# A change to a kernel

A Trainium2 kernel in raw Bass. Each change is traced through the code before it is run; then its result is given, and at the end why.

## The inputs

From the reference program:

~~~python
kernel_name = 'mk_sandwich_d1_jaxref_r8_15763e'
_drawn_inputs = setup_inputs
def setup_inputs(seed: int=0):
    np.random.seed(seed)
    _w = jnp.asarray
    def _L0_attn_setup():
        import jax, jax.numpy as jnp
        import numpy as np
        import math
        B, S, D = (4, 256, 128)
        H = 16
        HD = D // H
        DL = 32
        LAMBDA_DECAY = 0.01
        key = jax.random.key(seed)
        ks = jax.random.split(key, 8)
        sc = lambda fan_in: 1.0 / math.sqrt(fan_in)
        return {'x': jax.random.normal(ks[0], (B, S, D), dtype=jnp.float32), 'W_q': jax.random.normal(ks[1], (D, D), dtype=jnp.float32) * sc(D), 'W_k': jax.random.normal(ks[2], (D, D), dtype=jnp.float32) * sc(D), 'W_v': jax.random.normal(ks[3], (D, D), dtype=jnp.float32) * sc(D), 'W_o': jax.random.normal(ks[4], (D, D), dtype=jnp.float32) * sc(D), 'W_down_kv': jax.random.normal(ks[5], (D, DL), dtype=jnp.float32) * sc(D), 'W_up_k': jax.random.normal(ks[6], (DL, D), dtype=jnp.float32) * sc(DL), 'W_up_v': jax.random.normal(ks[7], (DL, D), dtype=jnp.float32) * sc(DL)}
    _L0_attn_in = _L0_attn_setup()
    def _L0_ffn_setup():
        import jax, jax.numpy as jnp
        import numpy as np
        DIM = 128
        HIDDEN = 384
        SCALE = 1.0 / 127.0
        def _dequant(w_int, dtype):
            return w_int.astype(dtype) * jnp.asarray(SCALE, dtype)
        key = jax.random.key(seed)
        k_x, k_g, k_u, k_d = jax.random.split(key, 4)
        x = jax.random.normal(k_x, (4, 256, DIM), dtype=jnp.float32)
        w_gate = jax.random.randint(k_g, (HIDDEN, DIM), -127, 128, dtype=jnp.int32)
        w_up = jax.random.randint(k_u, (HIDDEN, DIM), -127, 128, dtype=jnp.int32)
        w_down = jax.random.randint(k_d, (DIM, HIDDEN), -127, 128, dtype=jnp.int32)
        return {'x': x, 'w_gate': w_gate, 'w_up': w_up, 'w_down': w_down}
    _L0_ffn_in = _L0_ffn_setup()
    _d = {'L0_attn_x': _L0_attn_in['x'], 'L0_attn_W_q': _L0_attn_in['W_q'], 'L0_attn_W_k': _L0_attn_in['W_k'], 'L0_attn_W_v': _L0_attn_in['W_v'], 'L0_attn_W_o': _L0_attn_in['W_o'], 'L0_attn_W_down_kv': _L0_attn_in['W_down_kv'], 'L0_attn_W_up_k': _L0_attn_in['W_up_k'], 'L0_attn_W_up_v': _L0_attn_in['W_up_v'], 'L0_ffn_w_gate': _L0_ffn_in['w_gate'], 'L0_ffn_w_up': _L0_ffn_in['w_up'], 'L0_ffn_w_down': _L0_ffn_in['w_down']}
    _x0 = _d['L0_attn_x']
    _d['L0_attn_x'] = jax.random.normal(jax.random.fold_in(jax.random.key(seed), 1), (8, 512, 128), dtype=_x0.dtype)
    del _x0
    return _d
def setup_inputs(seed=0):
    import zlib
    import numpy as np
    out = dict(_drawn_inputs(seed))
    spreads = {}
    factors = {}
    for name, (base, spread) in spreads.items():
        noise = np.random.default_rng([zlib.crc32(name.encode()), seed]).standard_normal(out[name].shape)
        drawn = base * np.exp(spread * noise) if base else spread * noise
        out[name] = jnp.asarray(drawn.astype(out[name].dtype))
    for name, factor in factors.items():
        out[name] = (out[name] * factor).astype(out[name].dtype)
    return out
~~~

## The kernel

This version passes the check below. Parts that the changes do not touch are left out, as marked.

~~~python
from contextlib import ExitStack
import concourse.bass as bass
from concourse import mybir
F32 = mybir.dt.float32
BF16 = mybir.dt.bfloat16
I32 = mybir.dt.int32
ALU = mybir.AluOpType
ACT = mybir.ActivationFunctionType
B, S, D = 8, 512, 128
H, HD, DL = 16, 8, 32
HID = 384
P = 128
T = S // P
J = HID // P
HG = 4
NG = H // HG
SLOTS = 2 * T * NG
GS = SLOTS // NG
DECAY = 0.01
SCORE_SCALE = 1.0 / float(D) ** 0.5
DEQUANT = 1.0 / 127.0
EPS = 1e-5
Q_PART = (0, 0, 0, 1, 1, 2)
K_PART = (0, 1, 2, 0, 1, 0)
ROWS = HD * len(Q_PART)
MAX_ROW = 2 * ROWS
ALL_ROWS = MAX_ROW + 3
TWO_ONES = 0x3F803F80
QA, QB, KA, KB = range(4)
PRE = ((0, "xT", 0), (1, "q", 0), (3, "k", 0), (7, "v", 0), (27.5, "maxT", 4))
ATT = ((3.5, "maxT", 1), (11.5, "maxT", 2), (19.5, "maxT", 3), (9, "oT", 0), (18, "oT", 1), (26, "oT", 2))
POST = ((2, "oT", 3), (4, "aT", 0), (5, "y", 0), (13, "x1T", 0), (14, "gate", 0), (15, "gate", 1), (17, "up", 0),
        (19, "gate", 2), (21, "up", 1), (23, "up", 2),
        (24, "down", 0), (25, "down", 1), (27, "down", 2), (29, "down", 3))
SPLIT_STEPS = ((("form", 0), 2), (("form", 1), 4), (("rest", 0), 5), (("rest", 1), 7), (("third", 0), 9), (("third", 1), 10))
LEAD = 12
MAX_TILES = 2
def started(n):
    return max(n, 0) if isinstance(n, int) else n
def runs(p):
    if not isinstance(p, int):
        return True, True, True
    return 0 <= p + 1 < B, 0 <= p < B, p >= 1
def normalises(p):
    return not isinstance(p, int) or p + 2 < B
def jobs(p):
    pre, att, post = runs(p)
    return sorted(((PRE if pre else ()) + (ATT if att else ()) + (POST if post else ())), key=lambda job: job[0])
def jobs_of(p, n):
    return [(kind, i) for slot, kind, i in jobs(p) if slot == n]
def job_number(p, kind, i=0):
    def whole(n):
        return min(n, B) if isinstance(n, int) else n
    before = len(PRE) * whole(p + 1) + len(ATT) * started(p) + len(POST) * started(p - 1)
    return before + [(k, m) for _, k, m in jobs(p)].index((kind, i)) + 1
def max_tiles(p, n):
    g, first = (n + LEAD) // GS, (n + LEAD) % GS * MAX_TILES
    pre, att, _ = runs(p)
    if not (pre if g >= NG else att):
        return g, ()
    return g, range(first, first + MAX_TILES)
def wait(eng, sem, n):
    if isinstance(n, int) and n <= 0:
        return
    eng.wait_ge(sem, n)
def sandwich(nc, x, w_q, w_k, w_v, w_o, w_dkv, w_uk, w_uv, w_gate, w_up, w_down, out):
    with ExitStack() as ctx:
        def sb(name, shape, dt=F32):
            return ctx.enter_context(nc.sbuf_tensor(name, shape, dt))
        def psum(name, shape):
            return ctx.enter_context(nc.psum_tensor(name, shape, F32))
        def sem(name):
            return ctx.enter_context(nc.semaphore(name))
        spill = nc.dram_tensor("qk_parts", (4, 3, P, S), BF16, kind="Internal").ap()
        score = psum("score", [P, 2, 2, S])
        rowscore = psum("rowscore", [P, 2, S])
        o_acc = psum("o_acc", [P, S])
        work = psum("work", [P, S])
        q_op = [sb(f"q_op{i}", [P, H, S], BF16) for i in range(2)]
        ka_op = [sb(f"ka_op{i}", [P, H, S], BF16) for i in range(2)]
# ... lines 81 to 84 left out
        parts = sb("parts", [P, 3, 4, S], BF16)
        qk = sb("qk", [P, 2, S])
        x_in = sb("x_in", [P, T, D])
        x_res = sb("x_res", [P, T, D])
# ... lines 89 to 92 left out
        yn = sb("yn", [P, T, D])
        x1 = sb("x1", [P, T, D])
        x1n, x1n_t = x_res, xn_t
        gates = sb("gates", [P, 2, S])
        th = sb("th", [P, 2, S])
        attn_t = th[:, 0]
        hid = sb("hid", [P, J, S])
# ... lines 100 to 105 left out
        moments = [sb(f"moments{i}", [P, T, 2]) for i in range(4)]
        rstd = [sb(f"rstd{i}", [P, T]) for i in range(4)]
# ... lines 108 to 125 left out
        wffn = sb("wffn", [P, 3, J, P])
        x_tiles = x.rearrange("b (t p) d -> b p t d", p=P)
        out_tiles = out.rearrange("b (t p) d -> b p t d", p=P)
        x_loaded, xres_loaded, stored = sem("x_loaded"), sem("xres_loaded"), sem("stored")
        kv_loaded = sem("kv_loaded")
        w_loaded, spilled, operands_in, max_in = sem("w_loaded"), sem("spilled"), sem("operands_in"), sem("max_in")
        ident_ready, ages_ready, distances_ready = sem("ident_ready"), sem("ages_ready"), sem("distances_ready")
        grow_ready, distances_cut, fix_ready = sem("grow_ready"), sem("distances_cut"), sem("fix_ready")
        dequantised, sum_ready = sem("dequantised"), sem("sum_ready")
# ... lines 135 to 138 left out
        job_done, job_read = sem("job_done"), sem("job_read")
# ... lines 140 to 142 left out
        scales_ready = [sem(f"scales_ready_{n}") for n in ("x", "y", "x1", "f")]
        normed = [sem(f"normed_{n}") for n in ("x", "y", "x1", "f")]
        tanh_ready, product_ready, silu_ready = sem("tanh_ready"), sem("product_ready"), sem("silu_ready")
        ln_step = [sem(f"ln_step_{n}") for n in ("x", "y", "x1", "f")]
        x1_ready = sem("x1_ready")
        out_ready = sem("out_ready")
        rowscore_ready, rowscore_used = sem("rowscore_ready"), sem("rowscore_used")
# ... lines 150 to 153 left out
        passed = {e: sem(f"passed_{e}") for e in ("sp", "dve", "pool")}
        def wait_alone(eng, name, awaited, n):
            if isinstance(n, int):
                wait(eng, awaited, n)
            else:
                eng.wait_ge(awaited, n).then_inc(passed[name], 1)
        DMAS_IN = 4 * 3
        block = ctx.enter_context(nc.Block())
        def over_phases(phase):
            def engine(eng):
                for p in (-1, 0, 1):
                    phase(eng, p, p % 2)
                with eng.Fori(0, (B - 4) // 2) as i:
                    phase(eng, i * 2 + 2, 0)
                    phase(eng, i * 2 + 3, 1)
                for p in (B - 2, B - 1, B):
                    phase(eng, p, p % 2)
            return engine
        def batch_of(dram, b):
            return dram[bass.ds(b, 1)].rearrange("a p t d -> p (a t) d")
        def zero_rows(ops, op, i):
            ops.memset(op[i][0:MAX_ROW].rearrange("p h t -> p (h t)").bitcast(F32), 0.0).then_inc(op_zeroed[i], 1)
        def split(eng, ops, j, step, half):
            f = slice(2 * half, 2 * half + 2)
            if step == "form":
                eng.wait_ge(job_read, job_number(j - 1, "k" if half else "q"))
                wait(eng, part3_ready, 2 * j)
                ops.tensor_tensor(forms[:, f, :], qk[:, half:half + 1, :].broadcast_to([P, 2, S]),
                                  grow[:, half:half + 2, :], ALU.mult).then_inc(form_ready, 1)
            elif step == "rest":
                eng.wait_ge(part1_ready, 2 * j + half + 1)
                ops.tensor_tensor(forms[:, f, :], forms[:, f, :], parts[:, 0, f, :], ALU.subtract).then_inc(rest1_ready, 1)
            else:
                eng.wait_ge(part2_ready, 2 * j + half + 1)
                ops.tensor_tensor(parts[:, 2, f, :], forms[:, f, :], parts[:, 1, f, :], ALU.subtract).then_inc(part3_ready, 1)
        def sync_phase(sp, p, par):
# ... lines 190 to 192 left out
            def maxima_in(gg):
                op, g = (q_op[par] if gg < NG else q_op[nxt]), gg % NG
                wait_alone(sp, "sp", neg3_ready, NG * p + gg + 1)
                for c in range(3):
                    sp.dma_start(op[MAX_ROW + c:MAX_ROW + c + 1, g * HG:(g + 1) * HG, :]
                                 .rearrange("p h (q t) -> p (h q) t", q=T), neg_max[:, c, :]).then_inc(max_in, 16)
            if post:
                wait_alone(sp, "sp", job_done, job_number(p - 1, "x1T") if not isinstance(p, int) or p > 1 else 0)
                sp.dma_start(x_res[:], batch_of(x_tiles, p - 1)).then_inc(xres_loaded, 16)
            if normalises(p):
                wait_alone(sp, "sp", normed[0], 2 * (j + 1))
                sp.dma_start(x_in[:], batch_of(x_tiles, j + 1)).then_inc(x_loaded, 16)
            if pre:
                wait_alone(sp, "sp", operands_in, 16 * DMAS_IN * j)
            def parts_out(half):
                wait_alone(sp, "sp", part3_ready, 2 * j + half + 1)
                for form in (2 * half, 2 * half + 1):
                    sp.dma_start(spill[form].rearrange("c p t -> p c t"), parts[:, :, form, :]).then_inc(spilled, 16)
            def parts_in(half):
                wait_alone(sp, "sp", spilled, 64 * (j + 1) if att else 32 * (half + 1))
                for form in (2 * half, 2 * half + 1):
                    op = (q_op, q_op, ka_op, kb_op)[form][nxt]
                    row = ROWS if form in (QB, KB) else 0
                    for n in (3, 2, 1):
                        if form in (KA, KB):
                            src = spill[form, 0:n].rearrange("c (d h) t -> (c d) (h t)", d=HD)
                        else:
                            src = spill[form, 3 - n:4 - n].rearrange("c (d h) t -> c d (h t)", d=HD) \
                                .broadcast_to([n, HD, H * S])
                        sp.dma_start(op[row:row + n * HD].rearrange("p h t -> p (h t)"), src).then_inc(operands_in, 16)
                        row += n * HD
            if pre and not att:
                parts_out(0)
                parts_in(0)
                parts_out(1)
                sp.wait_ge(op_zeroed[nxt], 2)
                parts_in(1)
            if att:
                maxima_in(1)
            if pre and att:
# ... lines 233 to 236 left out
            if pre and att:
                wait_alone(sp, "sp", shifted, SLOTS * (j - 1))
                if isinstance(p, int) and p == 0:
                    sp.wait_ge(op_zeroed[nxt], 2)
                parts_in(0)
                parts_in(1)
            if att:
                maxima_in(3)
            if pre:
                maxima_in(4)
        @block.sync
        def _(sp):
            sync_phase(sp, -2, 0)
            for dst, src in ((wkv[:, 0, :], w_k), (wkv[:, 1, :], w_v), (wd_sb[:], w_dkv), (wup[:, 0, :], w_uk),
                             (wup[:, 1, :], w_uv), (wq_raw, w_q)):
                sp.dma_start(dst, src).then_inc(kv_loaded, 16)
            for dst, src in ((w_int[0], w_gate.rearrange("(j p) d -> p j d", p=P)),
                             (w_int[1], w_up.rearrange("(j p) d -> p j d", p=P)),
                             (w_int[2], w_down.rearrange("d (j p) -> d j p", p=P)), (wo_sb[:], w_o)):
                sp.dma_start(dst, src).then_inc(w_loaded, 16)
            sp.wait_ge(ones_set, 1)
            for op in ka_op + kb_op:
                sp.dma_start(op[MAX_ROW:ALL_ROWS], ones[:, None, :].broadcast_to([3, H, S])).then_inc(op_ones, 16)
            over_phases(sync_phase)(sp)
            sp.wait_ge(stored, 16 * B)
            sp.wait_ge(spilled, 16 * 4 * B)
        def pe_phase(pe, p, par):
            pre, att, post = runs(p)
            j, nxt = p + 1, 1 - par
            def scores(n):
                g, kt, pair = n // GS, n % GS // 2, n % 2
                if n == 0:
                    pe.wait_ge(operands_in, 16 * DMAS_IN * (p + 1))
                if n % GS == 0:
                    pe.wait_ge(max_in, 16 * 3 * (p * NG + g + 1))
                wait(pe, exp_done, SLOTS * p + n - 1)
                for i in range(2):
                    h = g * HG + 2 * pair + i
                    keys = slice(P * kt, P * kt + P)
                    bank = score[:, n % 2, i, :]
                    if kt < T - 1:
                        pe.matmul(bank[:, P * kt + P:S], ka_op[par][0:ALL_ROWS, h, keys],
                                  q_op[par][0:ALL_ROWS, h, P * kt + P:S], start=True, stop=True, skip_group_check=True)
                    if kt > 0:
                        pe.matmul(bank[:, 0:P * kt], kb_op[par][0:ALL_ROWS, h, keys],
                                  q_op[par][0:ALL_ROWS, h, 0:P * kt], start=True, stop=True, skip_group_check=True)
                    mm = pe.matmul(bank[:, keys], ka_op[par][0:MAX_ROW, h, keys], q_op[par][0:MAX_ROW, h, keys],
                                   start=True, stop=False, skip_group_check=True)
                mm.then_inc(score_ready, 1)
            def shift(n):
# ... lines 287 to 289 left out
                for i in range(2):
                    h = g * HG + 2 * pair + i
                    mm = pe.matmul(score[:, n % 2, i, keys], ka_op[par][MAX_ROW:ALL_ROWS, h, keys],
                                   q_op[par][MAX_ROW:ALL_ROWS, h, keys], start=False, stop=True, skip_group_check=True)
                mm.then_inc(shifted, 1)
            def row_scores(n):
                gg, tiles = max_tiles(p, n)
                side, g = (par if gg < NG else nxt), gg % NG
                for i in tiles:
                    if i == 0 and g == 0:
                        pe.wait_ge(operands_in, 16 * DMAS_IN * (j + 1))
                    wait(pe, rowscore_used, (NG * p + gg) * HG * T + i - 1)
                    h, qt = g * HG + i // T, i % T
                    pe.matmul(rowscore[:, i % 2, :], q_op[side][0:MAX_ROW, h, P * qt:P * qt + P],
                              ka_op[side][0:MAX_ROW, h, :], start=True, stop=True).then_inc(rowscore_ready, 1)
            def weighted(n):
                g, kt = n // GS, n % GS // 2
                pe.wait_ge(exp_done, SLOTS * p + n + 2)
                if kt == 0:
                    wait(pe, o_copied, NG * p + g)
                for i in range(HG):
                    mm = pe.matmul(o_acc[32 * i:32 * i + 32, :], v_op[par][:, kt, g * HG + i, :],
                                   probs[:, (n + i // 2) % 4, i % 2, :], start=kt == 0, stop=kt == T - 1)
                mm.then_inc(pv_done, 1)
            def weighted_last():
                if not post:
# ... lines 316 to 321 left out
            def turn_weights():
                for m in range(3):
                    pe.wait_ge(dequantised, m + 1)
                    for k in range(J):
                        mm = pe.transpose(score[:, 1, m, P * k:P * k + P] if m < 2 else o_acc[:, P * k:P * k + P],
                                          w_raw[:, m, P * k:P * k + P], ident[:])
                    mm.then_inc(turned, 1)
            def turn(src):
                for t in range(T):
                    mm = pe.transpose(work[:, P * t:P * t + P], src(t), ident[:])
                return mm
            def job(kind, i):
                wait(pe, job_read, job_number(p, kind, i) - 1)
                if kind == "xT":
                    pe.wait_ge(normed[0], 2 * (j + 1))
                    mm = turn(lambda t: xn[:, t, :])
                elif kind in "qk":
# ... lines 339 to 356 left out
                elif kind == "x1T":
                    pe.wait_ge(normed[2], 2 * p)
                    mm = turn(lambda t: x1n[:, t, :])
                elif kind in ("gate", "up"):
                    mm = pe.matmul(work[:], wffn[:, 0 if kind == "gate" else 1, i, :], x1n_t[:], start=True, stop=True)
                else:
                    for k in range(J):
                        mm = pe.matmul(work[:, 0:P], hid[:, k, P * i:P * i + P], wffn[:, 2, k, :],
                                       start=k == 0, stop=k == J - 1)
                mm.then_inc(job_done, 1)
            if isinstance(p, int) and p == 0:
                pe.wait_ge(op_ones, 16 * 4)
# ... lines 369 to 390 left out
        def _(pe):
            pe.wait_ge(ident_ready, 1)
            pe.wait_ge(sum_ready, 1)
            pe.transpose(score[:, 0, 0, 0:D], wkv[:, 0, :], ident[:]).then_inc(fold_done, 1)
            pe.wait_ge(fold_copied, 1)
            pe.matmul(score[0:DL, 0, 1, 0:D], wd_sb[:], wkv_sum_t[:], start=True, stop=True).then_inc(fold_done, 1)
            pe.wait_ge(fold_copied, 2)
            for i in range(2):
                mm = pe.matmul(score[:, 0, 0, D * i:D * i + D], lat_t[:], wup[:, i, :], start=True, stop=True)
            mm.then_inc(fold_done, 1)
            pe.wait_ge(fold_copied, 4)
            over_phases(pe_phase)(pe)
        def act_phase(act, p, par):
            pre, att, post = runs(p)
            j, nxt = p + 1, 1 - par
            def norm_apply(src, dst, which, b, half):
                if half == 0:
                    act.wait_ge(scales_ready[which], b + 1)
                for t in (2 * half, 2 * half + 1):
                    ins = nc.scalar.activation(dst[:, t, :], src[:, t, :], ACT.Identity,
                                               scale=rstd[which][:, t:t + 1], bias=mean_off[which][:, t:t + 1])
                ins.then_inc(normed[which], 1)
            def first_part(half):
                f = slice(2 * half, 2 * half + 2)
                act.wait_ge(form_ready, 2 * j + half + 1)
                wait(act, spilled, 64 * j)
                nc.scalar.copy(parts[:, 0, f, :], forms[:, f, :]).then_inc(part1_ready, 1)
            def second_part(half):
                f = slice(2 * half, 2 * half + 2)
                act.wait_ge(rest1_ready, 2 * j + half + 1)
                nc.scalar.copy(parts[:, 1, f, :], forms[:, f, :]).then_inc(part2_ready, 1)
            for n in range(SLOTS):
                if att:
                    act.wait_ge(shifted, SLOTS * p + n + 1)
                    wait(act, pv_done, SLOTS // 2 * p + n // 2 - 1)
                    nc.scalar.activation(probs[:, n % 4], score[:, n % 2], ACT.Exp,
                                         scale=SCORE_SCALE).then_inc(exp_done, 1)
                if (post and n == 0) or (att and n and n % GS == 0):
                    act.wait_ge(pv_done, SLOTS // 2 * p + n // 2)
                    wait(act, job_done, job_number(p, "oT", n // GS - 2) if n > GS else job_number(p, "oT", 3) if n and post
                         else job_number(p - 1, "oT", 2) if post else 0)
                    nc.scalar.copy(o_sb[:], o_acc[:]).then_inc(o_copied, 1)
                for kind, i in jobs_of(p, n):
                    if kind in ("maxT", "oT", "up"):
                        continue
                    act.wait_ge(job_done, job_number(p, kind, i))
                    if kind == "xT":
                        nc.scalar.copy(xn_t[:], work[:]).then_inc(job_read, 1)
                    elif kind in ("q", "k"):
                        nc.scalar.copy(qk[:, 0 if kind == "q" else 1, :], work[:]).then_inc(job_read, 1)
                    elif kind == "v":
                        wait(act, pv_done, SLOTS // 2 * (j - 1))
                        act.wait_ge(v_set, 1 + nxt)
                        nc.scalar.copy(v_op[nxt][:, :, :, 0:HD],
                                       work[:].rearrange("p (t h d) -> p t h d", t=T, h=H)).then_inc(job_read, 1)
                    elif kind == "aT":
                        nc.scalar.copy(attn_t, work[:]).then_inc(job_read, 1)
                    elif kind == "y":
                        wait(act, out_ready, p - 1)
                        nc.scalar.copy(yn[:].rearrange("p t d -> p (t d)"), work[:]).then_inc(job_read, 1)
                    elif kind == "x1T":
                        nc.scalar.copy(x1n_t[:], work[:]).then_inc(job_read, 1)
                    elif kind == "gate":
                        nc.scalar.copy(gates[:, i % 2], work[:]).then_inc(job_read, 1)
                        act.wait_ge(job_read, job_number(p, kind, i))
                        nc.scalar.activation(th[:, i % 2], gates[:, i % 2], ACT.Tanh, scale=0.5).then_inc(tanh_ready, 1)
                    elif kind == "down":
                        if i == 0:
                            act.wait_ge(x1_ready, p)
                        nc.scalar.copy(yn[:, i, :], work[:, 0:P]).then_inc(job_read, 1)
                if pre:
                    if n == 3:
                        first_part(0)
                    elif n == 5:
                        first_part(1)
# ... lines 466 to 469 left out
                if pre and not att and n == 10:
                    act.wait_ge(distances_cut, 2)
                    nc.scalar.activation(fix_row[:], fix_row[:], ACT.Exp, scale=2 * DECAY)
                    nc.scalar.activation(fix_key[:], fix_key[:], ACT.Exp, scale=2 * DECAY).then_inc(fix_ready, 1)
                    for m in range(3):
                        act.wait_ge(turned, m + 1)
                        src = score[:, 1, m, 0:HID] if m < 2 else o_acc[:, 0:HID]
                        nc.scalar.copy(wffn[:, m], src.rearrange("p (j q) -> p j q", j=J)).then_inc(turned_copied, 1)
                if normalises(p):
                    if n in (14, 16):
                        norm_apply(x_in, xn, 0, j + 1, (n - 14) // 2)
                if post:
                    if n in (7, 8):
                        norm_apply(yn, yn, 1, p - 1, n - 7)
                    elif n in (11, 12):
                        norm_apply(x1, x1n, 2, p - 1, n - 11)
                    elif n == 31:
                        norm_apply(yn, yn, 3, p - 1, 0)
                        norm_apply(yn, yn, 3, p - 1, 1)
        @block.scalar
        def _(act):
            act.wait_ge(ages_ready, 1)
            nc.scalar.activation(grow[:, 0, :], grow[:, 0, :], ACT.Exp, scale=-DECAY)
            nc.scalar.activation(grow[:, 2, :], grow[:, 2, :], ACT.Exp, scale=-DECAY)
            nc.scalar.activation(grow[:, 1, :], grow[:, 1, :], ACT.Exp, scale=DECAY).then_inc(grow_ready, 1)
            act.wait_ge(fold_done, 1)
            nc.scalar.copy(wkv_sum_t[:], score[:, 0, 0, 0:D]).then_inc(fold_copied, 1)
            act.wait_ge(fold_done, 2)
            nc.scalar.copy(lat_t[:], score[0:DL, 0, 1, 0:D]).then_inc(fold_copied, 1)
            act_phase(act, -2, 0)
            act.wait_ge(kv_loaded, 16 * 6)
            nc.scalar.copy(wq_sb[:].rearrange("p (d h) -> p h d", h=H),
                           wq_raw.rearrange("p (h d) -> p h d", h=H)).then_inc(fold_copied, 1)
            act.wait_ge(fold_done, 3)
            nc.scalar.copy(wkv_full[:, 0, :].rearrange("p (d h) -> p h d", h=H),
                           score[:, 0, 0, 0:D].rearrange("p (h d) -> p h d", h=H))
            nc.scalar.copy(wkv_full[:, 1, :], score[:, 0, 0, D:2 * D]).then_inc(fold_copied, 1)
            over_phases(act_phase)(act)
        def dve_phase(dve, p, par):
            pre, att, post = runs(p)
            j = p + 1
            def norm_sums(src, which, tiles=range(T)):
                for t in tiles:
                    ins = nc.vector.bn_stats(stats[which][:, t, :], src[:, t, :])
                if t == T - 1:
                    ins.then_inc(ln_step[which], 1)
            def norm_moments(which, b):
                step, st, mo = ln_step[which], stats[which], moments[which]
                wait_alone(dve, "dve", step, 3 * b + 1)
                for t in range(T):
                    ins = nc.vector.bn_aggr(mo[:, t, :], st[:, t, :])
                ins.then_inc(step, 1)
                dve.wait_ge(step, 3 * b + 2)
                nc.vector.tensor_scalar(mean_off[which][:], mo[:, :, 0], -1.0, None, ALU.mult)
                nc.vector.tensor_scalar(rstd[which][:], mo[:, :, 1], EPS, None, ALU.add).then_inc(step, 1)
            def fix(n):
                kt = n % GS // 2
                dve.wait_ge(score_ready, SLOTS * p + n + 1)
                block_ = score[:, n % 2, :, P * kt:P * kt + P]
                nc.vector.tensor_tensor(block_, block_, fix_key[:, None, :].broadcast_to([P, 2, P]),
                                        ALU.mult).then_inc(fixed, 1)
            def maximum(n, half):
                gg, tiles = max_tiles(p, n)
                for i in tiles[half:half + 1]:
                    wait_alone(dve, "dve", rowscore_ready, (NG * p + gg) * HG * T + i + 1)
                    first = P * (T - 1 - i % T)
                    nc.vector.tensor_tensor_reduce(out=max_junk[:, i % 2, :], in0=rowscore[:, i % 2, :],
                                                   in1=fix_row[:, first:first + S], scale=1.0, scalar=-3.0e38,
                                                   op0=ALU.mult, op1=ALU.max,
                                                   accum_out=row_max[:, gg % 2, i:i + 1]).then_inc(rowscore_used, 1)
            def heads_out(g, done_groups):
                sums = work[:].rearrange("p (t i c) -> p t i c", t=T, i=HG)
                nc.vector.reciprocal(den[:], sums[:, :, :, HD]).then_inc(den_ready, 1)
                dve.wait_ge(den_ready, done_groups + 1)
                dst = attn[:, :, g * HG * HD:(g + 1) * HG * HD].rearrange("p t (i d) -> p t i d", i=HG)
                nc.vector.tensor_tensor(dst, sums[:, :, :, 0:HD], den[:, :, :, None].broadcast_to([P, T, HG, HD]),
                                        ALU.mult).then_inc(job_read, 1)
            def split_maxima(n):
                for kind, i in jobs_of(p, n - .5):
                    mg = NG * p + i
                    raw = work[0:HG * T, 0:P]
                    dve.wait_ge(job_done, job_number(p, kind, i))
                    wait(dve, max_in, 48 * mg)
                    nc.vector.tensor_scalar(neg_max[:, 0, :], raw, -1.0, None, ALU.mult).then_inc(neg1_ready, 1)
                    dve.wait_ge(neg1_ready, mg + 1)
                    nc.vector.scalar_tensor_tensor(out=max_rest[:], in0=raw, scalar=-1.0, in1=neg_max[:, 0, :],
                                                   op0=ALU.mult, op1=ALU.subtract).then_inc(job_read, 1)
            for n in range(SLOTS):
                if att:
                    fix(n)
                if jobs_of(p, n):
                    split_maxima(n)
                if pre and not att:
                    for step, slot in SPLIT_STEPS:
                        if slot == n:
                            split(dve, nc.vector, j, *step)
                    if n == 11:
                        dve.wait_ge(fix_ready, 1)
                maximum(n, 0)
                if not jobs_of(p, n):
                    split_maxima(n)
                if post and n == 6:
                    dve.wait_ge(job_read, job_number(p, "y"))
                    norm_sums(yn, 1)
                if normalises(p) and n == 8:
                    dve.wait_ge(x_loaded, 16 * (j + 2))
                    norm_sums(x_in, 0)
                if post and n == 10:
                    dve.wait_ge(x1_ready, p)
                    norm_sums(x1, 2)
                if post and n > 0:
                    for kind, i in jobs_of(p, n - 1):
                        if kind == "down":
                            dve.wait_ge(job_read, job_number(p, "down", i))
                            norm_sums(yn, 3, (i,))
                maximum(n, 1)
                if normalises(p) and n == 8:
                    norm_moments(0, j + 1)
                if post and n in (6, 10, 30):
                    norm_moments({6: 1, 10: 2, 30: 3}[n], p - 1)
                for kind, i in jobs_of(p, n):
                    number = job_number(p, kind, i)
                    if kind == "oT":
                        dve.wait_ge(job_done, number)
                        heads_out(i, NG * (p - 1 if i == 3 else p) + i)
                    elif kind == "up":
                        dve.wait_ge(silu_ready, J * (p - 1) + i + 1)
                        dve.wait_ge(job_done, number)
                        nc.vector.tensor_tensor(hid[:, i, :], th[:, i % 2], work[:], ALU.mult).then_inc(job_read, 1)
        @block.vector
        def _(dve):
            nc.vector.memset(ones[:].bitcast(I32), TWO_ONES).then_inc(ones_set, 1)
            dve.wait_ge(kv_loaded, 16 * 6)
            nc.vector.tensor_tensor(wkv[:, 0, :], wkv[:, 0, :], wkv[:, 1, :], ALU.add).then_inc(sum_ready, 1)
            dve_phase(dve, -2, 0)
            zero_rows(nc.vector, ka_op, 0)
            dve.wait_ge(w_loaded, 16 * 4)
            for m in range(3):
                nc.vector.tensor_scalar(w_raw[:, m, :].rearrange("p (j d) -> p j d", j=J), w_int[m], DEQUANT,
                                        0.5 if m == 2 else 1.0, ALU.mult, ALU.mult).then_inc(dequantised, 1)
            dve.wait_ge(distances_ready, 2)
            nc.vector.tensor_scalar(fix_row[:], fix_row[:], 0.0, None, ALU.min).then_inc(distances_cut, 1)
            nc.vector.tensor_scalar(fix_key[:], fix_key[:], 0.0, None, ALU.min).then_inc(distances_cut, 1)
            dve.wait_ge(grow_ready, 1)
            over_phases(dve_phase)(dve)
        def pool_phase(pool, p, par):
            pre, att, post = runs(p)
            j = p + 1
            def inverse_root(which, b):
                pool.wait_ge(ln_step[which], 3 * b + 3)
                nc.gpsimd.tensor_tensor(rstd[which][:], rstd[which][:], minus_half[:], ALU.pow).then_inc(root_ready[which], 1)
                pool.wait_ge(root_ready[which], b + 1)
                nc.gpsimd.tensor_tensor(mean_off[which][:], mean_off[which][:], rstd[which][:],
                                        ALU.mult).then_inc(scales_ready[which], 1)
            for n in range(SLOTS):
                for kind, i in jobs_of(p, n - .5):
                    mg = NG * p + i
                    wait_alone(pool, "pool", job_read, job_number(p, kind, i))
                    nc.gpsimd.tensor_copy(neg_max[:, 1, :], max_rest[:]).then_inc(neg2_ready, 1)
                    pool.wait_ge(neg2_ready, mg + 1)
                    nc.gpsimd.tensor_tensor(neg_max[:, 2, :], max_rest[:], neg_max[:, 1, :],
                                            ALU.subtract).then_inc(neg3_ready, 1)
                for kind, i in jobs_of(p, n - 1):
                    if kind == "gate":
                        pool.wait_ge(tanh_ready, J * (p - 1) + i + 1)
                        nc.gpsimd.tensor_tensor(th[:, i % 2], th[:, i % 2], gates[:, i % 2], ALU.mult).then_inc(product_ready, 1)
                        pool.wait_ge(product_ready, J * (p - 1) + i + 1)
                        nc.gpsimd.tensor_tensor(th[:, i % 2], th[:, i % 2], gates[:, i % 2], ALU.add).then_inc(silu_ready, 1)
                if pre and att:
                    for step, slot in SPLIT_STEPS:
                        if slot == n and step[0] != "third":
                            split(pool, nc.gpsimd, j, *step)
                if post and n == 6:
                    inverse_root(1, p - 1)
                if post and n == 8:
                    pool.wait_ge(xres_loaded, 16 * p)
                    pool.wait_ge(normed[1], 2 * p)
                    wait(pool, stored, 16 * (p - 1))
                    nc.gpsimd.tensor_tensor(x1[:], yn[:], x_res[:], ALU.add).then_inc(x1_ready, 1)
                if pre and att and n == 9:
                    split(pool, nc.gpsimd, j, "third", 0)
# ... lines 651 to 655 left out
                    inverse_root(0, j + 1)
                if post and n == 30:
                    inverse_root(3, p - 1)
                if post and n == 31:
                    pool.wait_ge(normed[3], 2 * p)
                    nc.gpsimd.tensor_tensor(x1[:], yn[:], x1[:], ALU.add).then_inc(out_ready, 1)
                    pool.wait_ge(out_ready, p)
                    pool.dma_start(batch_of(out_tiles, p - 1), x1[:]).then_inc(stored, 16)
        @block.gpsimd
        def _(pool):
# ... lines 666 to 686 left out
INPUTS = ("L0_attn_x", "L0_attn_W_q", "L0_attn_W_k", "L0_attn_W_v", "L0_attn_W_o", "L0_attn_W_down_kv",
          "L0_attn_W_up_k", "L0_attn_W_up_v", "L0_ffn_w_gate", "L0_ffn_w_up", "L0_ffn_w_down")
def kernel(**inputs):
# ... lines 690 to 694 left out
    for name in INPUTS:
        a = np.ascontiguousarray(inputs[name])
        arrays[name] = a
        args.append(nc.dram_tensor(name, a.shape, mybir.dt.from_np(a.dtype), kind="ExternalInput").ap())
    out = nc.dram_tensor("out", (B, S, D), F32, kind="ExternalOutput").ap()
# ... lines 700 to 703 left out
~~~

## The check

Each version is built for the chip and then run in the instruction-level simulator with its race detector on. The run must end, and the outputs must be finite and agree with the reference within bounds. A version can fail by a data race, a semaphore race, a deadlock, NaN or inf, wrong values, a read of memory that it has not written, or a refusal by the build. The simulator fills memory that was never written with NaN and refuses most reads of bytes that still belong to an earlier tile.

## Change 1, to the kernel above

~~~diff
--- before.py
+++ after.py
@@ -33,6 +33,7 @@
         (19, "gate", 2), (21, "up", 1), (23, "up", 2),
         (24, "down", 0), (25, "down", 1), (27, "down", 2), (29, "down", 3))
 SPLIT_STEPS = ((("form", 0), 2), (("form", 1), 4), (("rest", 0), 5), (("rest", 1), 7), (("third", 0), 9), (("third", 1), 10))
+SPLIT_STEPS_0 = ((("form", 0), 1), (("rest", 0), 2), (("form", 1), 3), (("third", 0), 6), (("rest", 1), 7), (("third", 1), 8))
 LEAD = 12
 MAX_TILES = 2
 def started(n):
@@ -41,6 +42,8 @@
     if not isinstance(p, int):
         return True, True, True
     return 0 <= p + 1 < B, 0 <= p < B, p >= 1
+def ends(p):
+    return isinstance(p, int) and p == B
 def normalises(p):
     return not isinstance(p, int) or p + 2 < B
 def jobs(p):
@@ -127,8 +130,11 @@
         x_tiles = x.rearrange("b (t p) d -> b p t d", p=P)
         out_tiles = out.rearrange("b (t p) d -> b p t d", p=P)
         x_loaded, xres_loaded, stored = sem("x_loaded"), sem("xres_loaded"), sem("stored")
+        last_stored = sem("last_stored")
         kv_loaded = sem("kv_loaded")
-        w_loaded, spilled, operands_in, max_in = sem("w_loaded"), sem("spilled"), sem("operands_in"), sem("max_in")
+        w_loaded, max_in = sem("w_loaded"), sem("max_in")
+        spilled = [sem("q_spilled"), sem("k_spilled")]
+        operands_in = [sem("form_a_in"), sem("form_b_in")]
         ident_ready, ages_ready, distances_ready = sem("ident_ready"), sem("ages_ready"), sem("distances_ready")
         grow_ready, distances_cut, fix_ready = sem("grow_ready"), sem("distances_cut"), sem("fix_ready")
         dequantised, sum_ready = sem("dequantised"), sem("sum_ready")
@@ -157,7 +163,15 @@
                 wait(eng, awaited, n)
             else:
                 eng.wait_ge(awaited, n).then_inc(passed[name], 1)
-        DMAS_IN = 4 * 3
+        def last_th(i):
+            return (th[:, 0], th[:, 1], gates[:, 0])[i]
+        def ffn_bank(p, kind, i):
+            if kind == "down":
+                return score[:, i // 2, i % 2, 0:P] if ends(p) else work[:, 0:P]
+            if not ends(p):
+                return work[:]
+            return rowscore[:, int(kind == "up"), :] if i == 2 else score[:, i, int(kind == "up"), :]
+        DMAS_IN = 2 * 3
         block = ctx.enter_context(nc.Block())
         def over_phases(phase):
             def engine(eng):
@@ -203,14 +217,15 @@
                 wait_alone(sp, "sp", normed[0], 2 * (j + 1))
                 sp.dma_start(x_in[:], batch_of(x_tiles, j + 1)).then_inc(x_loaded, 16)
             if pre:
-                wait_alone(sp, "sp", operands_in, 16 * DMAS_IN * j)
+                for form in range(2):
+                    wait_alone(sp, "sp", operands_in[form], 16 * DMAS_IN * j)
             def parts_out(half):
                 wait_alone(sp, "sp", part3_ready, 2 * j + half + 1)
                 for form in (2 * half, 2 * half + 1):
-                    sp.dma_start(spill[form].rearrange("c p t -> p c t"), parts[:, :, form, :]).then_inc(spilled, 16)
-            def parts_in(half):
-                wait_alone(sp, "sp", spilled, 64 * (j + 1) if att else 32 * (half + 1))
-                for form in (2 * half, 2 * half + 1):
+                    sp.dma_start(spill[form].rearrange("c p t -> p c t"), parts[:, :, form, :]).then_inc(spilled[half], 16)
+            def parts_in(ops):
+                for form in ops:
+                    wait_alone(sp, "sp", spilled[form // 2], 32 * (j + 1))
                     op = (q_op, q_op, ka_op, kb_op)[form][nxt]
                     row = ROWS if form in (QB, KB) else 0
                     for n in (3, 2, 1):
@@ -219,14 +234,14 @@
                         else:
                             src = spill[form, 3 - n:4 - n].rearrange("c (d h) t -> c d (h t)", d=HD) \
                                 .broadcast_to([n, HD, H * S])
-                        sp.dma_start(op[row:row + n * HD].rearrange("p h t -> p (h t)"), src).then_inc(operands_in, 16)
+                        sp.dma_start(op[row:row + n * HD].rearrange("p h t -> p (h t)"), src).then_inc(operands_in[form % 2], 16)
                         row += n * HD
             if pre and not att:
                 parts_out(0)
-                parts_in(0)
                 parts_out(1)
+                parts_in((QA,))
                 sp.wait_ge(op_zeroed[nxt], 2)
-                parts_in(1)
+                parts_in((KA, QB, KB))
             if att:
                 maxima_in(1)
             if pre and att:
@@ -238,8 +253,7 @@
                 wait_alone(sp, "sp", shifted, SLOTS * (j - 1))
                 if isinstance(p, int) and p == 0:
                     sp.wait_ge(op_zeroed[nxt], 2)
-                parts_in(0)
-                parts_in(1)
+                parts_in((QA, KA, QB, KB))
             if att:
                 maxima_in(3)
             if pre:
@@ -258,15 +272,21 @@
             for op in ka_op + kb_op:
                 sp.dma_start(op[MAX_ROW:ALL_ROWS], ones[:, None, :].broadcast_to([3, H, S])).then_inc(op_ones, 16)
             over_phases(sync_phase)(sp)
-            sp.wait_ge(stored, 16 * B)
-            sp.wait_ge(spilled, 16 * 4 * B)
+            for i, half in enumerate((slice(0, 2), slice(2, 4))):
+                sp.wait_ge(out_ready, B + i)
+                sp.dma_start(out_tiles[B - 1, :, half, :], x1[:, half, :]).then_inc(last_stored, 16)
+            sp.wait_ge(last_stored, 16 * 2)
+            sp.wait_ge(stored, 16 * (B - 1))
+            for half in range(2):
+                sp.wait_ge(spilled[half], 32 * B)
         def pe_phase(pe, p, par):
             pre, att, post = runs(p)
             j, nxt = p + 1, 1 - par
             def scores(n):
                 g, kt, pair = n // GS, n % GS // 2, n % 2
                 if n == 0:
-                    pe.wait_ge(operands_in, 16 * DMAS_IN * (p + 1))
+                    for form in range(2):
+                        pe.wait_ge(operands_in[form], 16 * DMAS_IN * (p + 1))
                 if n % GS == 0:
                     pe.wait_ge(max_in, 16 * 3 * (p * NG + g + 1))
                 wait(pe, exp_done, SLOTS * p + n - 1)
@@ -297,11 +317,14 @@
                 side, g = (par if gg < NG else nxt), gg % NG
                 for i in tiles:
                     if i == 0 and g == 0:
-                        pe.wait_ge(operands_in, 16 * DMAS_IN * (j + 1))
+                        pe.wait_ge(operands_in[0], 16 * DMAS_IN * (j + 1))
+                        if att:
+                            pe.wait_ge(operands_in[1], 16 * DMAS_IN * (j + 1))
                     wait(pe, rowscore_used, (NG * p + gg) * HG * T + i - 1)
                     h, qt = g * HG + i // T, i % T
-                    pe.matmul(rowscore[:, i % 2, :], q_op[side][0:MAX_ROW, h, P * qt:P * qt + P],
-                              ka_op[side][0:MAX_ROW, h, :], start=True, stop=True).then_inc(rowscore_ready, 1)
+                    rows = slice(0, MAX_ROW if att else ROWS)
+                    pe.matmul(rowscore[:, i % 2, :], q_op[side][rows, h, P * qt:P * qt + P],
+                              ka_op[side][rows, h, :], start=True, stop=True).then_inc(rowscore_ready, 1)
             def weighted(n):
                 g, kt = n // GS, n % GS // 2
                 pe.wait_ge(exp_done, SLOTS * p + n + 2)
@@ -331,7 +354,12 @@
                     mm = pe.transpose(work[:, P * t:P * t + P], src(t), ident[:])
                 return mm
             def job(kind, i):
-                wait(pe, job_read, job_number(p, kind, i) - 1)
+                before = job_number(p, kind, i) - 1
+                if ends(p) and kind in ("gate", "up"):
+                    before = job_number(p, "x1T")
+                elif ends(p) and kind == "down":
+                    before = job_number(p, "down", 0) - 1
+                wait(pe, job_read, before)
                 if kind == "xT":
                     pe.wait_ge(normed[0], 2 * (j + 1))
                     mm = turn(lambda t: xn[:, t, :])
@@ -358,10 +386,11 @@
                     pe.wait_ge(normed[2], 2 * p)
                     mm = turn(lambda t: x1n[:, t, :])
                 elif kind in ("gate", "up"):
-                    mm = pe.matmul(work[:], wffn[:, 0 if kind == "gate" else 1, i, :], x1n_t[:], start=True, stop=True)
+                    mm = pe.matmul(ffn_bank(p, kind, i), wffn[:, 0 if kind == "gate" else 1, i, :], x1n_t[:],
+                                   start=True, stop=True)
                 else:
                     for k in range(J):
-                        mm = pe.matmul(work[:, 0:P], hid[:, k, P * i:P * i + P], wffn[:, 2, k, :],
+                        mm = pe.matmul(ffn_bank(p, kind, i), hid[:, k, P * i:P * i + P], wffn[:, 2, k, :],
                                        start=k == 0, stop=k == J - 1)
                 mm.then_inc(job_done, 1)
             if isinstance(p, int) and p == 0:
@@ -413,7 +442,7 @@
             def first_part(half):
                 f = slice(2 * half, 2 * half + 2)
                 act.wait_ge(form_ready, 2 * j + half + 1)
-                wait(act, spilled, 64 * j)
+                wait(act, spilled[half], 32 * j)
                 nc.scalar.copy(parts[:, 0, f, :], forms[:, f, :]).then_inc(part1_ready, 1)
             def second_part(half):
                 f = slice(2 * half, 2 * half + 2)
@@ -430,6 +459,8 @@
                     wait(act, job_done, job_number(p, "oT", n // GS - 2) if n > GS else job_number(p, "oT", 3) if n and post
                          else job_number(p - 1, "oT", 2) if post else 0)
                     nc.scalar.copy(o_sb[:], o_acc[:]).then_inc(o_copied, 1)
+                if pre and not att and n == 2:
+                    first_part(0)
                 for kind, i in jobs_of(p, n):
                     if kind in ("maxT", "oT", "up"):
                         continue
@@ -450,6 +481,8 @@
                         nc.scalar.copy(yn[:].rearrange("p t d -> p (t d)"), work[:]).then_inc(job_read, 1)
                     elif kind == "x1T":
                         nc.scalar.copy(x1n_t[:], work[:]).then_inc(job_read, 1)
+                    elif kind == "gate" and ends(p):
+                        nc.scalar.activation(last_th(i), ffn_bank(p, kind, i), ACT.Tanh, scale=0.5).then_inc(tanh_ready, 1)
                     elif kind == "gate":
                         nc.scalar.copy(gates[:, i % 2], work[:]).then_inc(job_read, 1)
                         act.wait_ge(job_read, job_number(p, kind, i))
@@ -457,9 +490,9 @@
                     elif kind == "down":
                         if i == 0:
                             act.wait_ge(x1_ready, p)
-                        nc.scalar.copy(yn[:, i, :], work[:, 0:P]).then_inc(job_read, 1)
+                        nc.scalar.copy(yn[:, i, :], ffn_bank(p, kind, i)).then_inc(job_read, 1)
                 if pre:
-                    if n == 3:
+                    if n == 3 and att:
                         first_part(0)
                     elif n == 5:
                         first_part(1)
@@ -479,13 +512,14 @@
                     if n in (14, 16):
                         norm_apply(x_in, xn, 0, j + 1, (n - 14) // 2)
                 if post:
-                    if n in (7, 8):
+                    if n in (7, 8) and not (ends(p) and n == 8):
                         norm_apply(yn, yn, 1, p - 1, n - 7)
-                    elif n in (11, 12):
+                    elif n in (11, 12) and not (ends(p) and n == 12):
                         norm_apply(x1, x1n, 2, p - 1, n - 11)
                     elif n == 31:
                         norm_apply(yn, yn, 3, p - 1, 0)
-                        norm_apply(yn, yn, 3, p - 1, 1)
+                        if not ends(p):
+                            norm_apply(yn, yn, 3, p - 1, 1)
         @block.scalar
         def _(act):
             act.wait_ge(ages_ready, 1)
@@ -513,6 +547,13 @@
                     ins = nc.vector.bn_stats(stats[which][:, t, :], src[:, t, :])
                 if t == T - 1:
                     ins.then_inc(ln_step[which], 1)
+            def norm_half(src, dst, which):
+                dve.wait_ge(scales_ready[which], p)
+                for t in (2, 3):
+                    ins = nc.vector.tensor_scalar(dst[:, t, :], src[:, t, :], moments[which][:, t, 0:1],
+                                                  rstd[which][:, t:t + 1], ALU.subtract, ALU.mult)
+                ins.then_inc(normed[which], 1)
+                dve.wait_ge(normed[which], 2 * p)
             def norm_moments(which, b):
                 step, st, mo = ln_step[which], stats[which], moments[which]
                 wait_alone(dve, "dve", step, 3 * b + 1)
@@ -560,7 +601,7 @@
                 if jobs_of(p, n):
                     split_maxima(n)
                 if pre and not att:
-                    for step, slot in SPLIT_STEPS:
+                    for step, slot in SPLIT_STEPS_0:
                         if slot == n:
                             split(dve, nc.vector, j, *step)
                     if n == 11:
@@ -571,9 +612,14 @@
                 if post and n == 6:
                     dve.wait_ge(job_read, job_number(p, "y"))
                     norm_sums(yn, 1)
-                if normalises(p) and n == 8:
+                if normalises(p) and n == (8 if att else 9):
                     dve.wait_ge(x_loaded, 16 * (j + 2))
                     norm_sums(x_in, 0)
+                if ends(p) and n == 8:
+                    norm_half(yn, yn, 1)
+                    dve.wait_ge(xres_loaded, 16 * p)
+                    dve.wait_ge(stored, 16 * (p - 1))
+                    nc.vector.tensor_tensor(x1[:], yn[:], x_res[:], ALU.add).then_inc(x1_ready, 1)
                 if post and n == 10:
                     dve.wait_ge(x1_ready, p)
                     norm_sums(x1, 2)
@@ -583,15 +629,29 @@
                             dve.wait_ge(job_read, job_number(p, "down", i))
                             norm_sums(yn, 3, (i,))
                 maximum(n, 1)
-                if normalises(p) and n == 8:
+                if normalises(p) and n == (8 if att else 9):
                     norm_moments(0, j + 1)
                 if post and n in (6, 10, 30):
                     norm_moments({6: 1, 10: 2, 30: 3}[n], p - 1)
+                if ends(p) and n == 11:
+                    norm_half(x1, x1n, 2)
+                if ends(p) and n == 31:
+                    norm_half(yn, yn, 3)
+                    for half in (slice(0, 2), slice(2, 4)):
+                        nc.vector.tensor_tensor(x1[:, half, :], yn[:, half, :], x1[:, half, :], ALU.add).then_inc(out_ready, 1)
                 for kind, i in jobs_of(p, n):
                     number = job_number(p, kind, i)
                     if kind == "oT":
                         dve.wait_ge(job_done, number)
                         heads_out(i, NG * (p - 1 if i == 3 else p) + i)
+                    elif kind == "gate" and ends(p):
+                        dve.wait_ge(tanh_ready, J * (p - 1) + i + 1)
+                        nc.vector.scalar_tensor_tensor(out=last_th(i), in0=last_th(i), scalar=1.0, in1=ffn_bank(p, kind, i),
+                                                       op0=ALU.add, op1=ALU.mult).then_inc(silu_ready, 1)
+                    elif kind == "up" and ends(p):
+                        dve.wait_ge(silu_ready, J * (p - 1) + i + 1)
+                        dve.wait_ge(job_done, number)
+                        nc.vector.tensor_tensor(hid[:, i, :], last_th(i), ffn_bank(p, kind, i), ALU.mult).then_inc(job_read, 2)
                     elif kind == "up":
                         dve.wait_ge(silu_ready, J * (p - 1) + i + 1)
                         dve.wait_ge(job_done, number)
@@ -630,7 +690,7 @@
                     nc.gpsimd.tensor_tensor(neg_max[:, 2, :], max_rest[:], neg_max[:, 1, :],
                                             ALU.subtract).then_inc(neg3_ready, 1)
                 for kind, i in jobs_of(p, n - 1):
-                    if kind == "gate":
+                    if kind == "gate" and not ends(p):
                         pool.wait_ge(tanh_ready, J * (p - 1) + i + 1)
                         nc.gpsimd.tensor_tensor(th[:, i % 2], th[:, i % 2], gates[:, i % 2], ALU.mult).then_inc(product_ready, 1)
                         pool.wait_ge(product_ready, J * (p - 1) + i + 1)
@@ -641,7 +701,7 @@
                             split(pool, nc.gpsimd, j, *step)
                 if post and n == 6:
                     inverse_root(1, p - 1)
-                if post and n == 8:
+                if post and n == 8 and not ends(p):
                     pool.wait_ge(xres_loaded, 16 * p)
                     pool.wait_ge(normed[1], 2 * p)
                     wait(pool, stored, 16 * (p - 1))
@@ -656,7 +716,7 @@
                     inverse_root(0, j + 1)
                 if post and n == 30:
                     inverse_root(3, p - 1)
-                if post and n == 31:
+                if post and n == 31 and not ends(p):
                     pool.wait_ge(normed[3], 2 * p)
                     nc.gpsimd.tensor_tensor(x1[:], yn[:], x1[:], ALU.add).then_inc(out_ready, 1)
                     pool.wait_ge(out_ready, p)
~~~

### Trace

**Step 1. The diff, hunk by hunk.**
- `SPLIT_STEPS_0`: new DVE slots for the p = -1 split. `ends(p)`: true only for the integer p = 8.
- Semaphores: adds `last_stored`; `spilled` and `operands_in` become pairs. `last_th` uses th[:,0], th[:,1], gates[:,0]; `ffn_bank` uses score and rowscore banks. `DMAS_IN` = 6.
- Sync: waits on both `operands_in`; `parts_in` takes forms; form order changes; the tail stores batch 7 in two halves.
- PE: two waits in `scores`; `row_scores` contracts 48 rows when not att; last-phase banks and `job_read` thresholds.
- ACT: `spilled[half]`; `first_part(0)` at n = 2 for p = -1; tanh straight from PSUM; half of each last norm dropped.
- DVE: `norm_half`, the last x1 add, gate products, `then_inc(job_read, 2)`, the final add; x norm sums at n = 9 when not att.
- Pool: gate, x1 and output work skipped at p = 8.

**Step 2. The p = -1 split: is there a cycle?** j = 0. DVE n=1, form 0, waits for q's `job_read`, given by ACT at n=1. ACT n=2, `first_part(0)`, waits `form_ready` 1. DVE n=2, rest 0, waits `part1_ready` 1. DVE n=3, form 1, waits for k, which ACT reads at n=3 after `first_part(0)`. ACT n=5 waits `form_ready` 2, already issued. DVE n=6 waits `part2_ready` 1, whose call slots are in the left-out lines 466 to 469. It needs only `rest1_ready` 1. DVE n=7 needs `part1_ready` 2; n=8 needs `part2_ready` 2. With the two ACT calls in half order, every producer precedes its consumer. The halves occupy forms 0:2 and 2:4, so form 1 does not touch the data that rest 0 reduces. No cycle appears in the printed lines.

**Step 3. Norm sums at n = 9.** This covers p = -2 and -1. For p = -2 the wait is `x_loaded` 16, for p = -1 it is 32. Sums and moments move together, so `ln_step[0]` still gets three increments per batch. ACT consumes at 14 and 16. Pool's slot is left out, but it can only wait longer; DVE before n = 9 waits for nothing that this norm yields.

**Step 4. Split spill semaphores.** Each `parts_out(half)` issues two DMAs, +32. QA=0 and QB=1 select `spilled[0]`; KA=2 and KB=3 select `spilled[1]`. Threshold 32*(j+1): 32 first, 160 at j=4, 256 at j=7. These are full totals, so no intermediate DMA count is trusted. ACT waits `spilled[half]` 32*j before rewriting `parts[:, 0, f]`, and the later parts of that half depend on it. Final wait 32*8 = 256 agrees. Could a new spill overwrite DRAM still being read? Sync waits for both `operands_in[form]` at 96*j first, covering all twelve reads.

**Step 5. Operand semaphores.** Each form has three DMAs: QA+KA give 96, QB+KB give 96, matching 16*6. Rows written are 24+16+8 = 48 = ROWS; QA fills q 0:48, QB 48:96, KA ka 0:48, KB kb 48:96. KA and KB still follow `sp.wait_ge(op_zeroed[nxt], 2)` at p=-1. QA preceded that wait before too, and q_op's 96 rows are all supplied by DMA.

**Step 6. 48-row row scores at p = -1.** Are the omitted products needed? ka rows 48:96 receive no form and are zero from `zero_rows`, so their contribution is 0. The shorter product is the same sum. It reads QA and KA data, and `pe.wait_ge(operands_in[0], 96)` covers both. At p=0, n=0, gg = 12//8 = 1 and tiles 8, 9 use 96 rows; the `i == 0 and g == 0` wait does not fire there. QB must then have landed. `scores(0)` waits for both semaphores at 96. Whether it precedes `row_scores(0)` is in left-out lines 369 to 390, so this place stays a residual risk. In steady phases the added `operands_in[1]` wait protects side nxt.

**Step 7. Last FFN banks.** p=8 has only the 14 POST jobs. Call x1T's number N. Gate/up pairs use score[0,0]/[0,1], score[1,0]/[1,1], rowscore[0]/[1], each index one 2 KiB bank. Could p=7 readers remain? The x1T read by ACT follows all its exps in program order, and the weighted matmuls wait for `exp_done`. DVE's fixes and row maxima precede its oT 3 read, which the serial `job_read` chain reaches before x1T. PE waits `job_read` N, which also covers the x1n_t copy.

ACT reads gate i, then DVE waits `tanh_ready` 21+i+1 before reading the same bank, so the two reads are ordered. Up i goes to another bank.

**Step 8. Counts and down.** Gates add nothing, ups add 2 each: N+2, N+4, N+6. Down 0 has number N+7, hence threshold N+6, requiring all three ups. All hid columns and gate/up bank reads are then finished. Down 0..3 write score[0,0], [0,1], [1,0], [1,1], one bank each, so they need not wait for one another. ACT makes N+7 to N+10, matching DVE's waits. Between x1T and down only DVE increments `job_read`, so no mixed increments meet a threshold. Is +2 legal? The Trainium skill's overview says DMA semaphores step by 16 and compute semaphores by 1. Whether the builder refuses a compute step of 2 is not shown; this is a small H risk.

**Step 9. Gate arithmetic.** Old: th*g+g. New: (th+1)*g, the same function, with 0.5 already in w_down. `scalar_tensor_tensor` and the up product each have one PSUM input, which satisfies the PSUM page's limit for VectorE. The `silu_ready` wait, 22 to 24, orders DVE's write before its read; the previous 21 pool increments were awaited at p=7. th[:,0] was attn_t: PE's y matmul precedes gate 0 on PE, and ACT waits for gate 0's `job_done`. gates[:,0] was read by pool in p=7, before silu, up and the job chain.

**Step 10. Split norms.** DVE waits `scales_ready` 8, computes (x-mean)*rstd for t=2,3, increments `normed`, then waits for 16; ACT supplies t=0,1. Scalars are fp32 [P,1]. Norm 1: moments at n=6, pool roots at 6, ACT at 7, DVE at 8, no cycle. DVE carries over the removed pool waits: `xres_loaded` 128 and `stored` 112. The x1 add gives `x1_ready` 8. Norm 2's half at n=11 writes x_res after DVE's own add; PE waits `normed[2]` 16. Norm 2's pool root is in a left-out line. Norm 3: the last sums and moments at n=30, pool root at 30, halves at 31.

**Step 11. Final store.** `out_ready` had 7; DVE's two adds make 8 and 9, and sync waits 8 for half 0:2, 9 for half 2:4. The pool increments are ordered before via `stored` 112. `last_stored` 32 and `stored` 16*7 close both DMA sets. Slices are [128, 2, 128] on both sides.

**Step 12. Weighing.** No printed line yields a fault. The riskiest new access is the write of down outputs over gate/up banks, closed by `before = job_number(p, "down", 0) - 1` with ups stepping by 2. What remains is the unseen order of `scores(0)` and `row_scores(0)` at p=0, a possible race, and the step of 2. The forecast is a pass.

Verdict before the run: it passes the check (chance of passing: 84 in 100).

### Result

The version passed the check.

## Why change 1 passed

A near version failed with a data race:

~~~text
PsumBankConflict: PSUM bank conflict (core 0): Activation READ(work) and the earlier PE WRITE(work) both use PSUM bank 7, partitions 0-31, and nothing orders them: the earlier instruction is PE instruction #3309 and engine Activation is only synchronized with PE instructions through #3300.
Prior Instruction I-4706 :  PE Matmult out=[dt.float32@work_set+384:[[512, 128], [1, 128]]] in=[dt.float32@wffn_set+1024:[[1152, 128], [1, 128]], dt.float32@hid_set+1408:[[1536, 128], [1, 128]]] start_tensor_calc=False stop_tensor_calc=True tile_size=(128, 128) tile_position=(0, 0)  update:S[job_done]++1
[cut]
~~~

From that version to this one:

~~~diff
--- before.py
+++ after.py
@@ -167,4 +167,6 @@
             return (th[:, 0], th[:, 1], gates[:, 0])[i]
         def ffn_bank(p, kind, i):
+            if kind == "down":
+                return score[:, i // 2, i % 2, 0:P] if ends(p) else work[:, 0:P]
             if not ends(p):
                 return work[:]
@@ -389,5 +391,5 @@
                 else:
                     for k in range(J):
-                        mm = pe.matmul(work[:, P * i:P * i + P], hid[:, k, P * i:P * i + P], wffn[:, 2, k, :],
+                        mm = pe.matmul(ffn_bank(p, kind, i), hid[:, k, P * i:P * i + P], wffn[:, 2, k, :],
                                        start=k == 0, stop=k == J - 1)
                 mm.then_inc(job_done, 1)
@@ -489,5 +491,5 @@
                         if i == 0:
                             act.wait_ge(x1_ready, p)
-                        nc.scalar.copy(yn[:, i, :], work[:, P * i:P * i + P]).then_inc(job_read, 1)
+                        nc.scalar.copy(yn[:, i, :], ffn_bank(p, kind, i)).then_inc(job_read, 1)
                 if pre:
                     if n == 3 and att:
~~~

In p = 8, PE gates all four down jobs on one threshold, `before = job_number(p, "down", 0) - 1`. With x1T numbered N, that is N+6, reached by three ups adding 2 each. Nothing then makes PE wait between down 0 and down 3 for ACT's copies, so the four need separate banks. `return score[:, i // 2, i % 2, 0:P] if ends(p)` supplies them, and the threshold also ends every DVE access to the gate and up banks reused there.

The near version kept that threshold but used disjoint columns, `work[:, P * i:P * i + P]`, of one bank. Its message shows the write at work+384 from hid+1408 (2*512+384): down 3, k = 2. At three matmuls per down, synchronisation through #3300 against #3309 likely means ACT was copying down 0. ACT's own `job_done` wait orders each copy only after its own matmul.

The deciding rule, in the message and the Trainium skill's PSUM page, is that two engines conflict by bank and quadrant even at different columns. In the original kernel `wait(pe, job_read, job_number(p, kind, i) - 1)` made PE await each preceding read.

The trace in hindsight. The forecast was right. Step 8 decided it: threshold N+6, "one bank each, so they need not wait for one another". The recounts hold: down 0 is N+7, `silu_ready` 22 to 24, `normed` 16, `stored` 112, `out_ready` 8 and 9. The pass settles, for builder and simulator, the doubt on `then_inc(job_read, 2)` and the unseen order of `scores(0)` and `row_scores(0)` at p = 0; neither is shown on a chip. Step 2 (the `second_part` call slots), step 6 (that order) and step 10 (norm 2's pool root) rested on left-out lines.

To carry over. When a change lets several PE jobs run on one earlier threshold instead of waiting for each preceding read, check that each job's output has its own PSUM bank; disjoint columns of one bank do not separate PE's write from ACT's read.
